# A change to a kernel

A Trainium2 kernel in raw Bass. Each change is traced through the code before it is run; then its result is given, and at the end why.

## The inputs

The reference program's inputs, by name, type and shape:

~~~text
x: float32 [16, 128, 256]
ctx_2048: float32 [16, 128, 256]
g_xattn: float32 [2]
g_ffn: float32 [2]
L0_xattn_time_decay: float32 [256]
L0_xattn_time_first: float32 [256]
L0_ffn_W_q: float32 [256, 128]
L0_ffn_keys: float32 [2, 64, 64]
L0_ffn_down_embed: float32 [512, 256]
L0_ffn_up_embed: float32 [512, 256]
L0_ffn_gate_w: float32 [256, 1024]
L0_ffn_up_w: float32 [256, 1024]
L0_ffn_down_w: float32 [1024, 256]
L1_xattn_Wq: float32 [256, 256]
L1_xattn_Wg: float32 [256, 256]
L1_xattn_bg: float32 [256]
L1_xattn_Wkv: float32 [512, 256]
L1_xattn_Wo: float32 [256, 256]
L1_ffn_expert_bias: float32 [8]
L1_ffn_gate_w: float32 [8, 256]
L1_ffn_w1: float32 [8, 128, 256]
L1_ffn_w2: float32 [8, 256, 128]
L1_ffn_w3: float32 [8, 128, 256]
L1_ffn_sw1: float32 [128, 256]
L1_ffn_sw2: float32 [256, 128]
L1_ffn_sw3: float32 [128, 256]
~~~

## The kernel

This version passes the check below. Parts that the changes do not touch are left out, as marked.

~~~python
from contextlib import ExitStack
import concourse.bass as bass
from concourse import mybir
ALU = mybir.AluOpType
ACT = mybir.ActivationFunctionType
F32 = mybir.dt.float32
F32R = mybir.dt.float32r
BF16 = mybir.dt.bfloat16
U32 = mybir.dt.uint32
AX_X = mybir.AxisListType.X
P = 128
NSEQ = 16
D = 256
C = D // P
GT = 4
GN = GT * P
NG = NSEQ // GT
NK = 64
TOPK = 8
NEXP = 512
EC = NEXP // P
HEADS = 16
HD = D // HEADS
HC = HEADS // C
KVW = P + HC
IC = 1024 // P
NE = 8
LN_EPS = 1e-5
Z_EPS = 1e-6
U_MOST = 60.0
LOWEST = -3.0e38
BANKS = 6
FIRST_MAINS = 3
GROUPS = [range(FIRST_MAINS), range(FIRST_MAINS, NG)]
TILES = NG * GT
def most_blocks(tiles):
    return (2 * P * tiles + NE * (P - 1)) // P
GROUP_BLOCKS = [most_blocks(len(mains) * GT) for mains in GROUPS]
GROUP_PAIRS = [(n + 1) // 2 for n in GROUP_BLOCKS]
PAIRS = sum(GROUP_PAIRS)
SENDS = 8
RESULTS = 6
ROW = D + 1
OUT_ROWS = 2 * P * TILES
LATER = KVW + TOPK * TOPK + C + (2 + C) * NE + TOPK + C * P + 4 * NK + NE * GT + GT + max(GROUP_BLOCKS) + P + 2 * TILES
PAD = P + 1
MAIN_FIRST = [0, 4, 8, 12]
WKV_FIRST = [0, 8, 4, 12]
MLP_UNITS = IC + EC
LAG = 3
RING = LAG + 1
UP = 2 * D
PEER_UP = D
UPS = IC * UP + EC * PEER_UP
def block_cols(w):
    return PEER_UP if w >= IC else UP
def block_at(w):
    return min(w, IC) * UP + max(w - IC, 0) * PEER_UP
def group_of(main):
    return 0 if main < FIRST_MAINS else 1
def pair_of(n):
    return (0, n) if n < GROUP_PAIRS[0] else (1, n - GROUP_PAIRS[0])
def pair_blocks(n):
    grp, i = pair_of(n)
    return min(2, GROUP_BLOCKS[grp] - 2 * i)
def steps(text):
    out = []
    for item in text.split(","):
        kind, g, *which = item.split()
        out += [(kind, int(g), int(part)) for part in which]
    return out
START = """wkv_in 0 0, setup 0 0, wkv_in 0 1, wkv_in 1 0, wkv_in 0 2, split 0 0, wkv_out 0 0, wkv_in 1 1, wkv_out 0 1, wkv_in 1 2,
    wkv_out 0 2 3, split 0 1, kv 0 0, wkv_out 0 4 5, kv 0 1, wkv_out 1 0, wkv_out 0 6 7, x_stats 0 0, wkv_out 1 1, mlp_in 0 0 1,
    wkv_out 1 2, mlp_in 0 2, wkv_out 1 3 4"""
PLAN = {
    ("mlp", 0): {
        1: "wkv_out 1 5, casts 0 0",
        2: "wkv_out 1 6 7, x_stats 1 0, kv 0 2",
        3: "route_in 0 1, kv 0 3, route_in 0 2, kv 0 4, route 0 0, wkv_in 2 0",
        4: "route 0 1, wkv_in 2 1, route 0 2 3, wkv_in 2 2",
        5: "route 0 4 5 6",
        6: "route 0 7 8, wkv_out 2 0",
        7: "wkv_out 2 1",
        8: "peer_in 0 0, wkv_out 2 2 3",
        9: "wkv_out 2 4 5, kv 1 0",
        10: "wkv_out 2 6 7, x_stats 2 0, kv 1 1",
        11: "mlp_in 1 0, kv 1 2",
        12: "mlp_in 1 1",
        13: "mlp 0 14 15, mlp_in 1 2, route_in 1 1 2",
    },
    ("mlp", 1): {
        1: "mlp_out 0 0, kv 1 3 4, route 1 0, kv 2 0",
        2: "route 1 1 2 3, kv 2 1",
        3: "route 1 4, wkv_in 3 0, kv 2 2",
        4: "route 1 5, wkv_in 3 1, kv 2 3",
        5: "wkv_in 3 2, route 1 6 7, kv 2 4",
        6: "route 1 8, wkv_out 3 0 1",
        7: "wkv_out 3 2 3",
        8: "peer_in 1 0, wkv_out 3 4 5",
        9: "kv 3 0",
        10: "wkv_out 3 6 7, x_stats 3 0, kv 3 1",
        11: "kv 3 2 3, mlp_in 2 0",
        12: "kv 3 4, clear 0 0, mlp_in 2 1",
        13: "mlp_in 2 2, route_in 2 1, mlp 1 14 15, route_in 2 2, route_in 3 1 2, qg 0 0 1",
    },
    ("mlp", 2): {
# ... lines 107 to 136 left out
LAST = """mlp_out 3 0, attn_in 3 0, shared 0 0 1, shared 1 0, shared 2 0, attn_in 3 1, shared 1 1, shared 2 1,
# ... lines 138 to 142 left out
SCHED = steps(START)
for f in range(NG):
    for part in range(1, MLP_UNITS + 2):
# ... lines 146 to 150 left out
        if part in PLAN[("mlp", f)]:
            SCHED += steps(PLAN[("mlp", f)][part])
SCHED += steps(LAST)
APPLY = {"wkv_in": 1, "route_in": 1, "attn_in": 1, "moe_in": 1, "mlp_in": 0}
TRANSPOSE = {kind: part + 1 for kind, part in APPLY.items()}
DEN_SCALE = {(0, 0): 0, (0, 1): 1, (1, 0): 0, (1, 1): 2}
NORM_ACT = {("wkv_in", 1), ("mlp_in", 0)}
XN_ORDER = {s[:2]: n for n, s in enumerate(s for s in SCHED if APPLY.get(s[0]) == s[2])}
SPLIT_ORDER = {s: n for n, s in enumerate(s for s in XN_ORDER if s[0] == "mlp_in")}
STATS = ("wkv_in", "x_stats", "attn_in", "moe_in")
STATS_ORDER = {s[:2]: n for n, s in enumerate(s for s in SCHED if s[0] in STATS and s[2] == 0)}
XN_COUNT = {s: sum(1 for r, m in XN_ORDER.items() if m <= n and (r in NORM_ACT) == (s in NORM_ACT))
            for s, n in XN_ORDER.items()}
ALL_UNITS = [("mlp", f, u) for f in range(NG) for u in range(MLP_UNITS)]
ROUTE_TURN = {s[1]: n for n, s in enumerate(s for s in SCHED if s[0] == "route" and s[2] == 2)}
HID_TURN = {s: n + 1 for n, s in enumerate(s for s in ALL_UNITS if s[2] >= IC)}
def wkv_seqs(g):
    return [WKV_FIRST[g] + t for t in range(GT)]
def route_seqs(g):
    return [2 * g, 2 * g + 1, 2 * g + 8, 2 * g + 9]
def main_seqs(f):
    return [MAIN_FIRST[f] + t for t in range(GT)]
def build(nc, io):
    with ExitStack() as ctx:
        def sb(name, shape, dt=F32):
            return ctx.enter_context(nc.sbuf_tensor(name, shape, dt))
        def sem(name):
            return ctx.enter_context(nc.semaphore(name))
        ring = [ctx.enter_context(nc.psum_tensor(f"ring{k}", [P, GN], F32)) for k in range(BANKS)]
        acc = [ctx.enter_context(nc.psum_tensor(f"acc{k}", [P, 2, D], F32)) for k in range(2)]
        x_nat = sb("x_nat", [P, NSEQ, D])
        kv_sum = sb("kv_sum", [P, NSEQ, C * KVW])
# ... lines 183 to 190 left out
        def const(width):
            at[0] += width
            return later[:, at[0] - width:at[0]]
        head_mask = const(KVW)
# ... lines 195 to 209 left out
        with nc.sbuf_tensor("ax_l", [P, C, GN], F32R) as ax_l:
# ... lines 211 to 216 left out
        with nc.sbuf_tensor("qg_h", [P, C, UP], F32R) as qg_h:
            pass
        wkv = sb("wkv", [P, C, 2 * D])
# ... lines 220 to 222 left out
        with nc.sbuf_tensor("qg_l", [P, C, UP], F32R) as qg_l:
# ... lines 224 to 259 left out
        k_e = [sb(f"k_e{k}", [P, D]) for k in range(2)]
        k_r = [sb(f"k_r{k}", [P, D]) for k in range(2)]
        v_x = [sb(f"v_x{k}", [P, C, KVW]) for k in range(2)]
        xt_h = sb("xt_h", [P, C, GN], F32R)
        xt_l = sb("xt_l", [P, C, GN], F32R)
        with nc.sbuf_tensor("ax_h", [P, C, GN], F32R) as ax_h:
# ... lines 266 to 307 left out
        with nc.sbuf_tensor("up_h", [P, UPS], F32R) as up_h:
# ... lines 309 to 311 left out
        x_rows = [nc.dram_tensor(f"x_rows{grp}", (n * P, ROW), F32, kind="Internal").ap()
                  for grp, n in enumerate(GROUP_BLOCKS)]
        y_rows = nc.dram_tensor("y_rows", (OUT_ROWS, D), F32, kind="Internal").ap()
# ... lines 315 to 335 left out
        later_loaded = sem("later_loaded")
# ... lines 337 to 342 left out
        ctx_loaded = [sem(f"ctx_loaded{g}") for g in range(NG)]
# ... lines 344 to 354 left out
        ev_ready = sem("ev_ready")
        first_values = sem("first_values")
        scanned = sem("scanned")
        own_scaled = sem("own_scaled")
        past_added = sem("past_added")
        recip_ready = sem("recip_ready")
        den_scaled = sem("den_scaled")
        den_ready = sem("den_ready")
        y_ready = sem("y_ready")
        k_ready = sem("k_ready")
        diff_ready = sem("diff_ready")
        exp_ready = sem("exp_ready")
        routes_ready = sem("routes_ready")
        exps_high = sem("exps_high")
# ... lines 369 to 396 left out
        def block_source(w):
            return io["w_mlp"][w] if w < IC else io["w_peer"][w - IC]
        place = {}
        last_xt_read = {}
        def full(eng, key):
            k, n = place[key]
            eng.wait_ge(bank_full[k], n)
            return ring[k]
        def freed(eng, key):
            k, n = place[key]
            eng.wait_ge(bank_free[k], n)
        def weigh_values(eng, g, c):
            ee_a, v = ee_a_of[g], v_of[g]
            eng.wait_ge(ctx_loaded[g], 16 * C)
            freed(eng, (("wkv_in", g), "T", c))
            va = ee_a[c][:, :, :].rearrange("p s (t j) -> p s t j", t=GT)[:, :, :, 1:]
            return eng.tensor_tensor(va[:, 0], va[:, 1], v[c][:, :].rearrange("p (t j) -> p t j", t=GT), ALU.mult)
        def by_token(words):
            return words.rearrange("p (t j) -> p t j", t=GT)[:, :, 1:]
        def past_of(g, c, s):
            return ee_b_of[g][c][:, s, :].rearrange("p (t j) -> p t j", t=GT)[:, :, 0:P]
        def add_past(eng, g, c, s):
            own = by_token(ee_a_of[g][c][:, s, :])
            return eng.scalar_tensor_tensor(own, own, own_weight[:, c:c + 1], past_of(g, c, s), ALU.mult, ALU.add)
        def last_stats(step, seqs):
            if step in STATS_ORDER:
                return STATS_ORDER[step]
            return max(STATS_ORDER[("x_stats", g)] for g in range(NG) if set(seqs) & set(wkv_seqs(g)))
        def step_seqs(step):
            return (main_seqs(step[1]) if step[0] in ("mlp_in", "attn_in", "moe_in") else
                    route_seqs(step[1]) if step[0] == "route_in" else wkv_seqs(step[1]))
        def shifted(step):
            return any(last_stats(s, step_seqs(s)) == STATS_ORDER[step] or
                       s[0] != "wkv_in" and step[0] == "x_stats" and set(step_seqs(s)) & set(wkv_seqs(step[1]))
                       for s in NORM_ACT)
        def free_sem(key):
            return bank_free[place[key][0]]
        def unit_of(f, u):
            return f * MLP_UNITS + u
        def hidden_made(eng, n):
            kind, f, u = ALL_UNITS[n]
            if ALL_UNITS[n] in HID_TURN:
                eng.wait_ge(hid_ready, HID_TURN[ALL_UNITS[n]])
            else:
                freed(eng, ((kind, f), "B", u))
        def sent(eng, grp):
            for k in range(SENDS):
                done = sum(1 for g in range(GROUPS[grp][-1] + 1) for n in range(2 * GT) if (g * 2 * GT + n) % SENDS == k)
                eng.wait_ge(row_sent[k], 16 * done)
        def y_done(eng, n):
            for k in range(RESULTS):
                blocks = sum(pair_blocks(m) for m in range(k, n, RESULTS))
                if blocks:
                    eng.wait_ge(y_sent[k], 16 * blocks)
        def fetch_tile(eng, t):
            y_done(eng, PAIRS)
            if t >= 2:
                eng.wait_ge(y_added, 1)
            rows = slice(((NG - 1) * GT + t) * 2 * P, ((NG - 1) * GT + t + 1) * 2 * P)
            eng.dma_start(tile_homes[t // 2][:, t % 2, :, :],
                          y_rows[rows].rearrange("(a p) d -> p a d", p=P)).then_inc(tile_back[t], 16)
        def by_seq(words):
            return words.rearrange("p (a j h) -> p a h j", a=2, h=2)
        def halves(words):
            return words.rearrange("p (a h j) -> p a h j", a=2, h=2)
        def load_rows(eng, g, b):
            eng.dma_start(x_nat[:, b:b + 2, :], io["x"][b:b + 2].rearrange("b p d -> p b d")).then_inc(x_loaded[g], 16)
        def xt_wait(eng, n):
            if n > 0:
                k, turn = place[last_xt_read[n - 1]]
                eng.wait_ge(bank_full[k], turn)
# ... lines 468 to 472 left out
        def _(pe):
            uses = [0]
            def open_bank(key):
                k, n = uses[0] % BANKS, uses[0] // BANKS + 1
                uses[0] += 1
                place[key] = (k, n)
                if n > 1:
                    pe.wait_ge(bank_free[k], n - 1)
                return ring[k]
            def close_bank(key, last):
                last.then_inc(bank_full[place[key][0]], 1)
            def transpose_xn(step):
                n = XN_ORDER[step]
                pe.wait_ge(xn_scaled if step in NORM_ACT else xn_ready, XN_COUNT[step])
                for c in range(C):
                    key = (step, "T", c)
                    bank = open_bank(key)
                    for t in range(GT):
                        last = pe.transpose(bank[:, t * P:(t + 1) * P], xn[n % 2][:, t, c * P:(c + 1) * P], ident)
                    close_bank(key, last)
            def three_pass(out, wh, wl, xh, xl, first, final):
                pe.matmul(out, wl, xh, start=first, stop=False, skip_group_check=True)
                pe.matmul(out, wh, xl, start=False, stop=False, skip_group_check=True)
                return pe.matmul(out, wh, xh, start=False, stop=final, skip_group_check=True)
            def block_up(step, name, u, place_of):
                key = (step, name, u)
                bank = open_bank(key)
                first = block_at(u)
                for c in range(C):
                    cols = slice(first + place_of(c) * P, first + (place_of(c) + 1) * P)
                    last = three_pass(bank[:, :], up_h[:, cols], up_l[:, cols], xt_h[:, c, :], xt_l[:, c, :],
                                      c == 0, c == C - 1)
                close_bank(key, last)
                return key
            def down(f, u):
                n = unit_of(f, u)
                if u == 0 and f > 0:
                    pe.wait_ge(acc_free, 2 * f)
                hidden_made(pe, n)
                final = u == MLP_UNITS - 1
                for t in range(GT):
                    tok = slice(t * P, (t + 1) * P)
                    last = pe.matmul(acc[t // 2][:, t % 2, :], act_s[n % RING][:, tok], w_down[:, u, :],
                                     start=u == 0 and t % 2 == 0, stop=final, skip_group_check=True)
                last.then_inc(down_done, 1)
            def shared_down(step, g):
                pe.wait_ge(shared_ready, g + 1)
                for p in range(2):
                    key = (step, "S", p)
                    bank = open_bank(key)
                    for t in range(2):
                        tok = slice((2 * p + t) * P, (2 * p + t + 1) * P)
                        last = pe.matmul(bank[:, t * D:(t + 1) * D], hid_shared[g][:, tok], w_shared_down, start=t == 0,
                                         stop=True, skip_group_check=True)
                    close_bank(key, last)
            def transpose_blocks(n):
                pe.wait_ge(blocks_loaded[n % 4], 16 * (n // 4 + 1))
                key = (("blk", n), "T")
                bank = open_bank(key)
                for c in range(C):
                    for j in range(pair_blocks(n)):
                        last = pe.transpose(bank[:, (c * 2 + j) * P:(c * 2 + j + 1) * P],
                                            x_blocks[n % 4][:, j, c * P:(c + 1) * P], ident)
                close_bank(key, last)
            def block_expert(n, j):
                grp, i = pair_of(n)
                return pe.value_load(block_e[0:1, grp, 2 * i + j:2 * i + j + 1], min_val=0, max_val=NE - 1)
            def block_ups(n, experts):
                freed(pe, (("blk", n), "T"))
                key = (("blk", n), "U")
                bank = open_bank(key)
                for j, e in enumerate(experts):
                    for c in range(C):
                        last = pe.matmul(bank[:, j * 2 * P:(j + 1) * 2 * P], x_block_t[n % 2][:, c, j * P:(j + 1) * P],
                                         up_e[:, bass.ds(e * UP + c * 2 * P, 2 * P)], start=c == 0, stop=c == C - 1)
                close_bank(key, last)
            def transpose_hidden(n):
                freed(pe, (("blk", n), "U"))
                key = (("blk", n), "H")
                bank = open_bank(key)
                for j in range(pair_blocks(n)):
                    last = pe.transpose(bank[:, j * P:(j + 1) * P], hid_blocks[n % 2][:, j * P:(j + 1) * P], ident)
                close_bank(key, last)
            def block_downs(n, experts):
                freed(pe, (("blk", n), "H"))
                key = (("blk", n), "D")
                bank = open_bank(key)
                for j, e in enumerate(experts):
                    last = pe.matmul(bank[:, j * D:(j + 1) * D], hid_block_t[n % 2][:, j * P:(j + 1) * P],
                                     w_down[:, bass.ds(e, 1), :].rearrange("p u d -> p (u d)"), start=True, stop=True)
                close_bank(key, last)
            def spread(step, name, k):
                key = (step, name)
                bank = open_bank(key)
                pe.matmul(bank[:, :], sel_exps[:, k, :], exps_t_l[:, :], start=True, stop=False)
                last = pe.matmul(bank[:, :], sel_exps[:, k, :], exps_t_h[:, :], start=False, stop=True)
                close_bank(key, last)
            pe.wait_ge(small_loaded, 16)
            first_use = set()
            experts = {}
            def once(name, sem, n):
                if name not in first_use:
                    first_use.add(name)
                    pe.wait_ge(sem, n)
            for kind, g, part in SCHED:
# ... lines 578 to 588 left out
                            last = pe.transpose(bank[:, (t * C + c) * P:(t * C + c + 1) * P],
                                                by_token(ee_a[c][:, 0, :])[:, 2 * p + t, :], ident)
                    close_bank(key, last)
                elif kind == "kv":
                    t = part
                    v = v_of[g]
                    once("wkv", wkv_loaded, 16)
                    once("pool_setup", pool_setup, 1)
                    if t == 0:
                        pe.wait_ge(ctx_loaded[g], 16 * C)
                    if t < GT:
                        key = (step, "K", t)
                        bank = open_bank(key)
                        for c in range(C):
                            last = pe.matmul(bank[:, :], v[c][:, t * P:(t + 1) * P], wkv[:, c, :],
                                             start=(c == 0), stop=(c == C - 1))
                        close_bank(key, last)
                    if t >= 1:
                        n = g * GT + t - 1
                        pe.wait_ge(k_ready, n + 1)
                        key = (step, "V", t - 1)
                        bank = open_bank(key)
                        for c in range(C):
                            last = pe.matmul(bank[:, c * KVW:(c + 1) * KVW], k_e[n % 2][:, c * P:(c + 1) * P],
                                             v_x[n % 2][:, c, :], start=True, stop=True)
                        close_bank(key, last)
                elif kind == "route" and part == 0:
                    once("later", later_loaded, 16)
                    for c in range(C):
# ... lines 618 to 674 left out
                elif kind == "attn":
# ... lines 676 to 698 left out
                    elif part < 8:
                        t = part - 4
                        if t == 0:
                            pe.wait_ge(qf_ready, C * (g + 1))
                        b = main_seqs(g)[t]
                        key = (step, "AT", t)
                        bank = open_bank(key)
# ... lines 706 to 780 left out
        def _(act):
            def split_high(w):
                first, cols = block_at(w), block_cols(w)
                act.wait_ge(stage_loaded[w % 2], 32 * (w // 2 + 1))
                act.activation(up_h[:, first:first + cols], stage[w % 2][:, 0:cols], ACT.Copy).then_inc(wsplit_h, 1)
            def cast_consts():
                act.wait_ge(later_loaded, 16)
                act.wait_ge(sel_loaded, 48)
                act.activation(key_iota[:, :, :].rearrange("p a b -> p (a b)"), key_iota_f, ACT.Copy)
                act.activation(rank_w[:, :], rank_f, ACT.Copy)
                act.activation(bias_g[:, :], bg_cols, ACT.Copy, scale=0.5)
                act.wait_ge(pool_setup, 1)
                act.activation(identb[:, :], ident, ACT.Copy)
                act.activation(sel_picks[:, :, :].rearrange("k c p -> k (c p)"), sel_picks_f, ACT.Copy)
                act.activation(sel_exps[:, :, :].rearrange("k c p -> k (c p)"), sel_exps_f,
                               ACT.Copy).then_inc(casts_ready, 1)
# ... lines 797 to 805 left out
            for kind, g, part in SCHED:
# ... lines 807 to 829 left out
                elif kind == "wkv_in" and part == 2:
# ... lines 831 to 835 left out
                    for c in range(C):
                        bank = full(act, (step, "T", c))
                        act.activation(by_token(ee_a[c][:, 1, :]), bank[:, :].rearrange("p (t s) -> p t s", t=GT), ACT.Exp,
                                       bias=bias_a[:, c:c + 1]).then_inc(free_sem((step, "T", c)), 1)
                elif kind == "wkv_out" and part in (2, 4):
                    c = part // 2 - 1
                    act.wait_ge(scanned, C * g + c + 1)
                    own = by_token(ee_a[c][:, 0, :])
                    act.activation(own, own, ACT.Copy, scale=own_weight[:, c:c + 1]).then_inc(own_scaled, 1)
                elif kind == "kv" and part < GT:
                    t = part
                    n = g * GT + t
                    bank = full(act, (step, "K", t))
                    if n >= 2:
                        prev = divmod(n - 2, GT)
                        full(act, (("kv", prev[0]), "V", prev[1]))
                    act.activation(k_e[n % 2][:, :], bank[:, 0:D], ACT.Exp)
                    act.activation(k_r[n % 2][:, :], bank[:, 0:D], ACT.Relu)
                    act.activation(v_x[n % 2][:, :, 0:P], bank[:, D:].rearrange("p (c m) -> p c m", c=C),
                                   ACT.Copy).then_inc(free_sem((step, "K", t)), 1)
                elif kind == "split":
                    split_high(part)
                elif kind == "casts" and part == 0:
                    cast_consts()
                elif kind == "route_in" and part == 2:
                    for c in range(C):
                        bank = full(act, (step, "T", c))
                        act.activation(rx_of[g][c], bank[:, :], ACT.Copy).then_inc(free_sem((step, "T", c)), 1)
                elif kind == "route" and part == 0:
                    bank = full(act, (step, "Q"))
                    if g > 1:
                        act.wait_ge(routes_ready, ROUTE_TURN[g - 2] + 1)
                    act.activation(logits_of[g % 2][:, :, :].rearrange("p a b -> p (a b)"), bank[:, :], ACT.Copy).then_inc(free_sem((step, "Q")), 1)
                elif kind == "route" and part == 1:
                    bank = full(act, (step, "R"))
                    act.activation(logits_of[g % 2][:, :, :].rearrange("p a b -> p (a b)"), bank[:, :],
                                   ACT.Copy).then_inc(free_sem((step, "R")), 1)
                elif kind == "route" and part == 4:
                    act.wait_ge(diff_ready, ROUTE_TURN[g] + 1)
                    act.activation(pair_d[:, :, :], pair_d[:, :, :], ACT.Exp)
                    act.activation(exps[:, g, :, 0:TOPK + NK], exps[:, g, :, 0:TOPK + NK], ACT.Exp).then_inc(exp_ready, 1)
                elif kind == "mlp_in" and part == 2:
                    xt_wait(act, SPLIT_ORDER[step])
                    for c in range(C):
                        bank = full(act, (step, "T", c))
                        act.activation(xt_h[:, c, :], bank[:, :], ACT.Copy).then_inc(high_ready, 1)
                elif kind == "qg":
                    act.wait_ge(attn_loaded, 32)
                    full(act, (("kv", NG - 1), "K", GT - 1))
                    act.activation(qg_h[:, part, :], wqg[:, part, :], ACT.Copy).then_inc(qg_high, 1)
                elif kind == "attn_in" and part == 2:
                    for c in range(C):
                        bank = full(act, (step, "T", c))
                        act.activation(ax_h[:, c, :], bank[:, :], ACT.Copy).then_inc(attn_high, 1)
                elif kind == "moe_in" and part == 2:
                    for c in range(C):
                        bank = full(act, (step, "T", c))
                        act.activation(xt_f[:, c, :], bank[:, :], ACT.Copy).then_inc(free_sem((step, "T", c)), 1)
                elif kind == "attn" and part < 2:
                    c = part
# ... lines 896 to 900 left out
                    act.activation(er_s[:, 0, :], bank[:, :], ACT.Exp)
                    act.activation(er_s[:, 1, :], bank[:, :], ACT.Relu).then_inc(free_sem((step, "Q", c)), 1)
                elif kind == "attn" and part < 4:
                    c = part - 2
# ... lines 905 to 908 left out
                    act.activation(gate_t[:, c, :], bank[:, :], ACT.Tanh, bias=bias_g[:, c:c + 1],
                                   scale=0.5).then_inc(free_sem((step, "G", c)), 1)
                elif kind == "moe" and part == 0:
                    bank = full(act, (step, "S"))
# ... lines 913 to 917 left out
                                   ACT.Copy).then_inc(free_sem((("peer_in", g), "PT")), 1)
# ... lines 919 to 988 left out
        def _(dve):
            links = [0]
            def link(ins):
                links[0] += 1
                ins.then_inc(dve_link, 1)
                dve.wait_ge(dve_link, links[0])
            def free(key, ins):
                ins.then_inc(free_sem(key), 1)
                freed(dve, key)
            def moments(step, seqs):
                n = STATS_ORDER[step] % 2
                kept = mean_rstd[:, seqs[0]:seqs[0] + GT, :] if step[0] == "x_stats" else mv[:, n, :, :]
                for t, b in enumerate(seqs):
                    last = dve.bn_stats(stats[:, n, t, :], x_nat[:, b, :])
                link(last)
                for t in range(GT):
                    last = dve.bn_aggr(kept[:, t, :], stats[:, n, t, :])
                link(last)
                if shifted(step):
                    dve.tensor_scalar(minus_mean[:, n, :], kept[:, :, 0], -1.0, None, ALU.mult)
                dve.tensor_scalar(var_eps[:, n, :], kept[:, :, 1], LN_EPS, None, ALU.add).then_inc(var_ready, 1)
# ... lines 1010 to 1023 left out
            def residual(out, bank, gate):
                return dve.scalar_tensor_tensor(out, bank, gates[:, gate:gate + 1], out, ALU.mult, ALU.add)
            for kind, g, part in SCHED:
# ... lines 1027 to 1047 left out
                elif kind == "wkv_out" and part < 6:
                    if part < 2:
                        c = part
                        freed(dve, (("wkv_in", g), "T", c))
                        for s in (1, 0):
                            if s == 0 and (g > 0 or c > 0):
                                dve.wait_ge(ev_ready, C * g + c)
                            last = dve.tensor_tensor_scan(ee_b[c][:, s, :], decay[:, c, :], ee_a[c][:, s, :], 0.0,
                                                          ALU.mult, ALU.add)
# ... lines 1057 to 1069 left out
                elif step == ("wkv_in", 0) and part == 2:
                    weigh_values(dve, 0, 0).then_inc(first_values, 1)
                    dve.wait_ge(first_values, 1)
                elif kind == "wkv_out":
                    p = part - 6
                    bank = full(dve, (step, "Y", p))
                    b = seqs[2 * p]
                    free((step, "Y", p), residual(x_nat[:, b:b + 2, :].rearrange("p t d -> p (t d)"), bank[:, :], 0))
                elif kind == "kv":
                    t = part
                    if t < GT:
                        n = g * GT + t
                        freed(dve, (step, "K", t))
                        dve.scalar_tensor_tensor(k_e[n % 2][:, :], k_e[n % 2][:, :], 1.0, k_r[n % 2][:, :], ALU.min,
                                                 ALU.add).then_inc(k_ready, 1)
                    if t > 0:
                        bank = full(dve, (step, "V", t - 1))
                        if g == 0:
                            dve.wait_ge(later_loaded, 16)
                        free((step, "V", t - 1), dve.tensor_tensor(
                            kv_sum[:, seqs[t - 1], :].rearrange("p (c m) -> p c m", c=C),
                            bank[:, 0:C * KVW].rearrange("p (c m) -> p c m", c=C),
                            head_mask.unsqueeze(1).broadcast_to([P, C, KVW]), ALU.mult))
                elif kind == "route" and part == 2:
                    freed(dve, (step, "R"))
                    for r in range(8):
# ... lines 1096 to 1106 left out
                elif kind == "route" and part == 4:
# ... lines 1108 to 1113 left out
                    dve.tensor_tensor(exps[:, g, :, TOPK:TOPK + NK], logits[:, 4:8, :],
                                      top_v[:, 4:8, 0:1].broadcast_to([P, 4, NK]), ALU.subtract).then_inc(diff_ready, 1)
                    dve.wait_ge(diff_ready, ROUTE_TURN[g] + 1)
                elif kind == "route" and part == 5:
# ... lines 1118 to 1174 left out
                                      ALU.subtract).then_inc(free_sem((("peer_in", g), "ET")), 1)
# ... lines 1176 to 1364 left out
        def _(pool):
            def split_low(w):
                first, cols = block_at(w), block_cols(w)
                low = up_l[:, first:first + cols]
                pool.wait_ge(wsplit_h, w + 1)
                pool.tensor_tensor(low, stage[w % 2][:, 0:cols], up_h[:, first:first + cols].bitcast(F32),
                                   ALU.subtract).then_inc(wsplit_l, 1)
# ... lines 1372 to 1384 left out
            for kind, g, part in SCHED:
# ... lines 1386 to 1400 left out
                        pool.tensor_tensor(moved, minus_mean[:, n % 2, :], out, ALU.mult).then_inc(rstd_ready, 1)
                    else:
                        pool.tensor_tensor(out, var_eps[:, n % 2, :], minus_half[:, :], ALU.pow).then_inc(rstd_ready, 1)
                elif kind == "wkv_in" and part == 2:
                    for c in range(g == 0, C):
                        weigh_values(pool, g, c).then_inc(ev_ready, 1)
                elif kind == "wkv_out" and part < 3:
                    for c in range(C):
                        if DEN_SCALE.get((g, c)) == part:
                            den = by_token(ee_a[c][:, 1, :])
                            pool.wait_ge(den_scaled, C * g + c + 1)
                            pool.tensor_tensor(den, den, past_of(g, c, 1), ALU.add).then_inc(den_ready, 1)
                elif kind == "wkv_out" and part in (3, 5):
                    c = part // 2 - 1
                    y = by_token(ee_a[c][:, 0, :])
                    pool.wait_ge(own_scaled, C * g + c + 1)
                    pool.tensor_tensor(y, y, past_of(g, c, 0), ALU.add).then_inc(past_added, 1)
                    pool.wait_ge(past_added, C * g + c + 1)
                    pool.wait_ge(recip_ready, C * g + c + 1)
                    pool.tensor_tensor(y, y, by_token(ee_a[c][:, 1, :]), ALU.mult).then_inc(y_ready, 1)
                elif kind == "split":
                    split_low(part)
                elif kind == "qg":
                    pool.wait_ge(qg_high, part + 1)
                    pool.tensor_tensor(qg_l[:, part, :], wqg[:, part, :], qg_h[:, part, :].bitcast(F32),
                                       ALU.subtract).then_inc(qg_low, 1)
                elif kind == "clear":
                    pool.wait_ge(k_ready, NSEQ)
                    pool.memset(spare_row[:, 0:D], 0.0)
                    pool.iota(spare_row[:, D:].bitcast(U32), [[0, 1]], base=OUT_ROWS,
                              channel_multiplier=1).then_inc(zeros_ready, 1)
# ... lines 1432 to 1451 left out
        def _(sp):
            def load_x(g):
                for p in range(2):
                    b = wkv_seqs(g)[2 * p]
                    load_rows(sp, g, b)
            def load_block(w):
                if w >= MLP_UNITS:
                    return
                if w >= 2:
                    sp.wait_ge(wsplit_l, w - 1)
                cols = block_cols(w)
                sp.dma_start(stage[w % 2][:, 0:cols], block_source(w)[:, 0:cols]).then_inc(stage_loaded[w % 2], 16)
                sp.dma_start(w_down[:, w, :], block_source(w)[:, cols:]).then_inc(stage_loaded[w % 2], 16)
            def load_ctx(g):
                for c in range(C):
                    sp.dma_start(v_of[g][c][:, :], io["ctx_t"][g, :, c, :]).then_inc(ctx_loaded[g], 16)
            def load_pair(n):
                if n >= PAIRS:
                    return
                grp, i = pair_of(n)
                sent(sp, grp)
                if n >= 4:
                    full(sp, (("blk", n - 4), "T"))
                    sp.wait_ge(home_ready, n - 3)
                wide = pair_blocks(n)
                sp.dma_start(x_blocks[n % 4][:, 0:wide, :],
                             x_rows[grp][i * 2 * P:(i * 2 + wide) * P].rearrange("(j p) d -> p j d", p=P)).then_inc(
                    blocks_loaded[n % 4], 16)
            load_rows(sp, 0, wkv_seqs(0)[0])
            load_ctx(0)
            load_x(1)
            sp.dma_start(wkv[:, :, :], io["wkv"]).then_inc(wkv_loaded, 16)
            load_ctx(1)
            load_block(0)
            load_block(1)
            sp.dma_start(later[:, :], io["later"]).then_inc(later_loaded, 16)
            for dst, name in ((key_iota_f, "key_iota"), (sel_picks_f, "sel_picks"), (sel_exps_f, "sel_exps")):
                sp.dma_start(dst, io[name]).then_inc(sel_loaded, 16)
            load_x(2)
            load_x(3)
            stores = 0
            for kind, g, part in SCHED:
                step = (kind, g)
                if step == ("kv", 0) and part == GT:
                    sp.wait_ge(first_values, 1)
                    sp.wait_ge(ev_ready, C - 1)
                    full(sp, (step, "K", GT - 1))
                    load_ctx(2)
                elif step == ("kv", 1) and part == GT:
                    sp.wait_ge(ev_ready, C * 2 - 1)
                    full(sp, (step, "K", GT - 1))
                    load_ctx(3)
# ... lines 1504 to 1507 left out
                elif kind == "clear":
                    sp.wait_ge(zeros_ready, 1)
                    for grp, n in enumerate(GROUP_BLOCKS):
                        sp.dma_start(x_rows[grp].rearrange("(n p) d -> p n d", p=P),
                                     spare_row.unsqueeze(1).broadcast_to([P, n, ROW])).then_inc(rows_cleared, 16)
                    sp.wait_ge(wsplit_l, MLP_UNITS)
                    sp.dma_start(stage[0][:, :], io["w_moe"][0][:, 0:UP]).then_inc(shared_loaded, 16)
                    sp.dma_start(w_shared_down, io["w_moe"][0][:, UP:]).then_inc(shared_loaded, 16)
                elif kind == "expert":
                    e = part
                    sp.wait_ge(down_done, unit_of(NG - 1, e) + 1)
                    sp.dma_start(up_e[:, e * UP:(e + 1) * UP], io["w_moe"][1 + e][:, 0:UP]).then_inc(experts_loaded, 16)
                    sp.dma_start(w_down[:, e, :], io["w_moe"][1 + e][:, UP:]).then_inc(experts_loaded, 16)
# ... lines 1521 to 1544 left out
def kernel(**inputs):
# ... lines 1546 to 1549 left out
    def chunked(w):
        return np.ascontiguousarray(w.reshape(-1, P, w.shape[-1]).transpose(1, 0, 2))
    def blocks(ups, down):
        up = np.stack(ups).reshape(len(ups), C, P, -1, P).transpose(3, 2, 1, 0, 4)
        return np.concatenate([up.reshape(-1, P, C * len(ups) * P), down.reshape(-1, P, D)], 2)
    def everywhere(v):
        return np.ascontiguousarray(np.broadcast_to(v, (P,) + v.shape))
    ctx_t = a["ctx_2048"].transpose(2, 0, 1)
    ctx_g = np.stack([ctx_t[:, wkv_seqs(g), :].reshape(C, P, GN).transpose(1, 0, 2) for g in range(NG)])
    keys = a["L0_ffn_keys"]
# ... lines 1560 to 1576 left out
    arrays = {
# ... lines 1578 to 1582 left out
        "later": np.concatenate([
# ... lines 1584 to 1586 left out
            everywhere(np.tile(np.minimum(np.arange(GT, dtype=f32), 1), NE)),
# ... lines 1588 to 1603 left out
    for name, v in arrays.items():
        v = np.ascontiguousarray(v)
        feeds[f"in_{name}"] = v
        io[name] = nc.dram_tensor(f"in_{name}", v.shape, mybir.dt.from_np(v.dtype), kind="ExternalInput").ap()
    io["out"] = nc.dram_tensor("out_x", (NSEQ, P, D), F32, kind="ExternalOutput").ap()
# ... lines 1609 to 1612 left out
~~~

## The check

Each version is built for the chip and then run in the instruction-level simulator with its race detector on. The run must end, and the outputs must be finite and agree with the reference within bounds. A version can fail by a data race, a semaphore race, a deadlock, NaN or inf, wrong values, a read of memory that it has not written, or a refusal by the build. The simulator fills memory that was never written with NaN and refuses most reads of bytes that still belong to an earlier tile. The race detector takes semaphore waits and drains, with what follows from them, as order. Queue order serves between TensorE's matmuls and transposes, except in the row-tile case below; on another engine it does not order a compute instruction's write after an earlier compute instruction's read, whatever the distance. It also counts as data races, when nothing orders them, two engines on one PSUM bank and 32-partition quadrant, reads included; two matmuls from different row tiles of one tiling mode into one bank and quadrant; and two Pool instructions in which different Q7 cores both read or both write the same 16 partitions, the cores being counted from each operand's start partition. A wait on an engine's compute instruction covers its earlier compute instructions. Most reads of SBUF or PSUM bytes last written under another tensor's name are refused, padding included.

## Change 1, to the kernel above

~~~diff
--- before.py
+++ after.py
@@ -69,38 +69,40 @@
         kind, g, *which = item.split()
         out += [(kind, int(g), int(part)) for part in which]
     return out
-START = """wkv_in 0 0, setup 0 0, wkv_in 0 1, wkv_in 1 0, wkv_in 0 2, split 0 0, wkv_out 0 0, wkv_in 1 1, wkv_out 0 1, wkv_in 1 2,
-    wkv_out 0 2 3, split 0 1, kv 0 0, wkv_out 0 4 5, kv 0 1, wkv_out 1 0, wkv_out 0 6 7, x_stats 0 0, wkv_out 1 1, mlp_in 0 0 1,
-    wkv_out 1 2, mlp_in 0 2, wkv_out 1 3 4"""
+START = """wkv_in 0 0, setup 0 0, wkv_in 0 1, wkv_in 1 0, wkv_in 0 2, kv_k 0 0, kv_e 0 0, wkv_out 0 0, wkv_in 1 1, kv_k 0 1,
+    wkv_out 0 1, wkv_in 1 2, wkv_out 0 2, kv_e 0 1, kv_v 0 0, kv_c 0 0, wkv_out 0 3 4, kv_k 0 2, kv_e 0 2, wkv_in 1 3,
+    wkv_out 0 5, kv_v 0 1, kv_c 0 1, wkv_in 1 4, split 0 0, kv_k 0 3, kv_e 0 3, kv_v 0 2, kv_c 0 2, wkv_out 1 0,
+    wkv_out 0 6 7, kv_k 1 0, kv_e 1 0, kv_v 0 3, kv_c 0 3, x_stats 0 0, split 0 1, wkv_out 1 1, kv_k 1 1 2,
+    mlp_in 0 0 1, kv_v 1 0, wkv_out 1 2, mlp_in 0 2, kv_c 1 0, kv_e 1 1, wkv_out 1 3 4"""
 PLAN = {
     ("mlp", 0): {
-        1: "wkv_out 1 5, casts 0 0",
-        2: "wkv_out 1 6 7, x_stats 1 0, kv 0 2",
-        3: "route_in 0 1, kv 0 3, route_in 0 2, kv 0 4, route 0 0, wkv_in 2 0",
-        4: "route 0 1, wkv_in 2 1, route 0 2 3, wkv_in 2 2",
+        1: "kv_v 1 1, wkv_out 1 5, casts 0 0, kv_e 1 2, kv_c 1 1",
+        2: "wkv_out 1 6 7, x_stats 1 0",
+        3: "kv_v 1 2, kv_c 1 2, route_in 0 1 2, route 0 0, wkv_in 2 0",
+        4: "route 0 1, wkv_in 2 1, route 0 2 3, wkv_in 2 2 3 4",
         5: "route 0 4 5 6",
         6: "route 0 7 8, wkv_out 2 0",
         7: "wkv_out 2 1",
-        8: "peer_in 0 0, wkv_out 2 2 3",
-        9: "wkv_out 2 4 5, kv 1 0",
-        10: "wkv_out 2 6 7, x_stats 2 0, kv 1 1",
-        11: "mlp_in 1 0, kv 1 2",
-        12: "mlp_in 1 1",
+        8: "kv_k 1 3, kv_e 1 3, peer_in 0 0, kv_v 1 3, kv_c 1 3, wkv_out 2 2 3",
+        9: "wkv_out 2 4 5",
+        10: "wkv_out 2 6 7, x_stats 2 0, kv_m 0 0 1 2 3",
+        11: "mlp_in 1 0, kv_m 1 0 1",
+        12: "mlp_in 1 1, kv_m 1 2 3",
         13: "mlp 0 14 15, mlp_in 1 2, route_in 1 1 2",
     },
     ("mlp", 1): {
-        1: "mlp_out 0 0, kv 1 3 4, route 1 0, kv 2 0",
-        2: "route 1 1 2 3, kv 2 1",
-        3: "route 1 4, wkv_in 3 0, kv 2 2",
-        4: "route 1 5, wkv_in 3 1, kv 2 3",
-        5: "wkv_in 3 2, route 1 6 7, kv 2 4",
+        1: "mlp_out 0 0, route 1 0, kv_k 2 0, kv_e 2 0",
+        2: "route 1 1 2 3, kv_k 2 1, kv_v 2 0, kv_c 2 0, kv_e 2 1",
+        3: "route 1 4, wkv_in 3 0, kv_k 2 2, kv_v 2 1, kv_c 2 1, kv_e 2 2",
+        4: "route 1 5, wkv_in 3 1, kv_k 2 3, kv_v 2 2, kv_c 2 2, kv_e 2 3",
+        5: "wkv_in 3 2 3 4, route 1 6 7, kv_v 2 3, kv_c 2 3",
         6: "route 1 8, wkv_out 3 0 1",
-        7: "wkv_out 3 2 3",
-        8: "peer_in 1 0, wkv_out 3 4 5",
-        9: "kv 3 0",
-        10: "wkv_out 3 6 7, x_stats 3 0, kv 3 1",
-        11: "kv 3 2 3, mlp_in 2 0",
-        12: "kv 3 4, clear 0 0, mlp_in 2 1",
+        7: "wkv_out 3 2 3, kv_k 3 0, kv_e 3 0",
+        8: "peer_in 1 0, wkv_out 3 4 5, kv_k 3 1, kv_v 3 0, kv_c 3 0, kv_e 3 1",
+        9: "kv_k 3 2, kv_v 3 1, kv_c 3 1, kv_e 3 2, kv_m 2 0 1 2 3",
+        10: "wkv_out 3 6 7, x_stats 3 0, kv_k 3 3, kv_v 3 2, kv_c 3 2, kv_e 3 3",
+        11: "kv_v 3 3, kv_c 3 3, mlp_in 2 0",
+        12: "clear 0 0, kv_m 3 0 1 2 3, mlp_in 2 1",
         13: "mlp_in 2 2, route_in 2 1, mlp 1 14 15, route_in 2 2, route_in 3 1 2, qg 0 0 1",
     },
     ("mlp", 2): {
@@ -153,6 +155,7 @@
 SCHED += steps(LAST)
 APPLY = {"wkv_in": 1, "route_in": 1, "attn_in": 1, "moe_in": 1, "mlp_in": 0}
 TRANSPOSE = {kind: part + 1 for kind, part in APPLY.items()}
+OPEN_GROUPS = (0, 1)
 DEN_SCALE = {(0, 0): 0, (0, 1): 1, (1, 0): 0, (1, 1): 2}
 NORM_ACT = {("wkv_in", 1), ("mlp_in", 0)}
 XN_ORDER = {s[:2]: n for n, s in enumerate(s for s in SCHED if APPLY.get(s[0]) == s[2])}
@@ -362,6 +365,9 @@
         den_ready = sem("den_ready")
         y_ready = sem("y_ready")
         k_ready = sem("k_ready")
+        k_negative = sem("k_negative")
+        k_parts = sem("k_parts")
+        kv_masked = sem("kv_masked")
         diff_ready = sem("diff_ready")
         exp_ready = sem("exp_ready")
         routes_ready = sem("routes_ready")
@@ -415,6 +421,9 @@
             return words.rearrange("p (t j) -> p t j", t=GT)[:, :, 1:]
         def past_of(g, c, s):
             return ee_b_of[g][c][:, s, :].rearrange("p (t j) -> p t j", t=GT)[:, :, 0:P]
+        def k_made(eng, n):
+            opened = len(OPEN_GROUPS) * GT
+            eng.wait_ge(k_parts if n < opened else k_ready, n + 1 if n < opened else n + 1 - opened)
         def add_past(eng, g, c, s):
             own = by_token(ee_a_of[g][c][:, s, :])
             return eng.scalar_tensor_tensor(own, own, own_weight[:, c:c + 1], past_of(g, c, s), ALU.mult, ALU.add)
@@ -589,29 +598,30 @@
                             last = pe.transpose(bank[:, (t * C + c) * P:(t * C + c + 1) * P],
                                                 by_token(ee_a[c][:, 0, :])[:, 2 * p + t, :], ident)
                     close_bank(key, last)
-                elif kind == "kv":
+                elif kind == "kv_k":
                     t = part
                     v = v_of[g]
                     once("wkv", wkv_loaded, 16)
+                    pe.wait_ge(ctx_loaded[g], 16 * C)
+                    key = (step, "K", t)
+                    bank = open_bank(key)
+                    for c in range(C):
+                        last = pe.matmul(bank[:, :], v[c][:, t * P:(t + 1) * P], wkv[:, c, :],
+                                         start=(c == 0), stop=(c == C - 1))
+                    close_bank(key, last)
+                elif kind == "kv_v":
+                    n = g * GT + part
                     once("pool_setup", pool_setup, 1)
-                    if t == 0:
-                        pe.wait_ge(ctx_loaded[g], 16 * C)
-                    if t < GT:
-                        key = (step, "K", t)
-                        bank = open_bank(key)
-                        for c in range(C):
-                            last = pe.matmul(bank[:, :], v[c][:, t * P:(t + 1) * P], wkv[:, c, :],
-                                             start=(c == 0), stop=(c == C - 1))
-                        close_bank(key, last)
-                    if t >= 1:
-                        n = g * GT + t - 1
-                        pe.wait_ge(k_ready, n + 1)
-                        key = (step, "V", t - 1)
-                        bank = open_bank(key)
-                        for c in range(C):
-                            last = pe.matmul(bank[:, c * KVW:(c + 1) * KVW], k_e[n % 2][:, c * P:(c + 1) * P],
-                                             v_x[n % 2][:, c, :], start=True, stop=True)
-                        close_bank(key, last)
+                    k_made(pe, n)
+                    key = (step, "V", part)
+                    bank = open_bank(key)
+                    keys = (k_e, k_r) if g in OPEN_GROUPS else (k_e,)
+                    for c in range(C):
+                        for m, rows in enumerate(keys):
+                            last = pe.matmul(bank[:, c * KVW:(c + 1) * KVW], rows[n % 2][:, c * P:(c + 1) * P],
+                                             v_x[n % 2][:, c, :], start=m == 0, stop=m == len(keys) - 1,
+                                             skip_group_check=True)
+                    close_bank(key, last)
                 elif kind == "route" and part == 0:
                     once("later", later_loaded, 16)
                     for c in range(C):
@@ -699,6 +709,7 @@
                     elif part < 8:
                         t = part - 4
                         if t == 0:
+                            once("kv_sum", kv_masked, NSEQ)
                             pe.wait_ge(qf_ready, C * (g + 1))
                         b = main_seqs(g)[t]
                         key = (step, "AT", t)
@@ -842,17 +853,23 @@
                     act.wait_ge(scanned, C * g + c + 1)
                     own = by_token(ee_a[c][:, 0, :])
                     act.activation(own, own, ACT.Copy, scale=own_weight[:, c:c + 1]).then_inc(own_scaled, 1)
-                elif kind == "kv" and part < GT:
-                    t = part
-                    n = g * GT + t
-                    bank = full(act, (step, "K", t))
+                elif kind == "kv_e":
+                    n = g * GT + part
+                    key = (("kv_k", g), "K", part)
+                    bank = full(act, key)
                     if n >= 2:
                         prev = divmod(n - 2, GT)
-                        full(act, (("kv", prev[0]), "V", prev[1]))
-                    act.activation(k_e[n % 2][:, :], bank[:, 0:D], ACT.Exp)
+                        full(act, (("kv_v", prev[0]), "V", prev[1]))
+                    act.activation(k_e[n % 2][:, :], bank[:, 0:D], ACT.Relu, scale=-1.0).then_inc(k_negative, 1)
                     act.activation(k_r[n % 2][:, :], bank[:, 0:D], ACT.Relu)
                     act.activation(v_x[n % 2][:, :, 0:P], bank[:, D:].rearrange("p (c m) -> p c m", c=C),
-                                   ACT.Copy).then_inc(free_sem((step, "K", t)), 1)
+                                   ACT.Copy).then_inc(free_sem(key), 1)
+                    act.wait_ge(k_negative, n + 1)
+                    act.activation(k_e[n % 2][:, :], k_e[n % 2][:, :], ACT.Exp, scale=-1.0).then_inc(k_parts, 1)
+                elif kind == "kv_c":
+                    key = (("kv_v", g), "V", part)
+                    bank = full(act, key)
+                    act.activation(kv_sum[:, wkv_seqs(g)[part], :], bank[:, 0:C * KVW], ACT.Copy).then_inc(free_sem(key), 1)
                 elif kind == "split":
                     split_high(part)
                 elif kind == "casts" and part == 0:
@@ -881,7 +898,7 @@
                         act.activation(xt_h[:, c, :], bank[:, :], ACT.Copy).then_inc(high_ready, 1)
                 elif kind == "qg":
                     act.wait_ge(attn_loaded, 32)
-                    full(act, (("kv", NG - 1), "K", GT - 1))
+                    full(act, (("kv_k", NG - 1), "K", GT - 1))
                     act.activation(qg_h[:, part, :], wqg[:, part, :], ACT.Copy).then_inc(qg_high, 1)
                 elif kind == "attn_in" and part == 2:
                     for c in range(C):
@@ -1075,21 +1092,6 @@
                     bank = full(dve, (step, "Y", p))
                     b = seqs[2 * p]
                     free((step, "Y", p), residual(x_nat[:, b:b + 2, :].rearrange("p t d -> p (t d)"), bank[:, :], 0))
-                elif kind == "kv":
-                    t = part
-                    if t < GT:
-                        n = g * GT + t
-                        freed(dve, (step, "K", t))
-                        dve.scalar_tensor_tensor(k_e[n % 2][:, :], k_e[n % 2][:, :], 1.0, k_r[n % 2][:, :], ALU.min,
-                                                 ALU.add).then_inc(k_ready, 1)
-                    if t > 0:
-                        bank = full(dve, (step, "V", t - 1))
-                        if g == 0:
-                            dve.wait_ge(later_loaded, 16)
-                        free((step, "V", t - 1), dve.tensor_tensor(
-                            kv_sum[:, seqs[t - 1], :].rearrange("p (c m) -> p c m", c=C),
-                            bank[:, 0:C * KVW].rearrange("p (c m) -> p c m", c=C),
-                            head_mask.unsqueeze(1).broadcast_to([P, C, KVW]), ALU.mult))
                 elif kind == "route" and part == 2:
                     freed(dve, (step, "R"))
                     for r in range(8):
@@ -1401,20 +1403,33 @@
                         pool.tensor_tensor(moved, minus_mean[:, n % 2, :], out, ALU.mult).then_inc(rstd_ready, 1)
                     else:
                         pool.tensor_tensor(out, var_eps[:, n % 2, :], minus_half[:, :], ALU.pow).then_inc(rstd_ready, 1)
-                elif kind == "wkv_in" and part == 2:
-                    for c in range(g == 0, C):
-                        weigh_values(pool, g, c).then_inc(ev_ready, 1)
-                elif kind == "wkv_out" and part < 3:
+                elif kind == "wkv_in" and (part == 2 and g == 0 or part > 2):
+                    weigh_values(pool, g, C - 1 if g == 0 else part - 3).then_inc(ev_ready, 1)
+                elif kind == "kv_e" and g not in OPEN_GROUPS:
+                    n = g * GT + part
+                    pool.wait_ge(k_parts, n + 1)
+                    pool.tensor_tensor(k_e[n % 2][:, :], k_e[n % 2][:, :], k_r[n % 2][:, :], ALU.add).then_inc(k_ready, 1)
+                elif kind == "kv_m":
+                    if g == 0 and part == 0:
+                        pool.wait_ge(later_loaded, 16)
+                    freed(pool, (("kv_v", g), "V", part))
+                    rows = kv_sum[:, wkv_seqs(g)[part], :].rearrange("p (c m) -> p c m", c=C)
+                    pool.tensor_tensor(rows, rows, head_mask.unsqueeze(1).broadcast_to([P, C, KVW]),
+                                       ALU.mult).then_inc(kv_masked, 1)
+                elif kind == "wkv_out" and part in (0, 1, 2, 4):
                     for c in range(C):
                         if DEN_SCALE.get((g, c)) == part:
                             den = by_token(ee_a[c][:, 1, :])
                             pool.wait_ge(den_scaled, C * g + c + 1)
                             pool.tensor_tensor(den, den, past_of(g, c, 1), ALU.add).then_inc(den_ready, 1)
+                    if part >= 2:
+                        c = part // 2 - 1
+                        y = by_token(ee_a[c][:, 0, :])
+                        pool.wait_ge(own_scaled, C * g + c + 1)
+                        pool.tensor_tensor(y, y, past_of(g, c, 0), ALU.add).then_inc(past_added, 1)
                 elif kind == "wkv_out" and part in (3, 5):
                     c = part // 2 - 1
                     y = by_token(ee_a[c][:, 0, :])
-                    pool.wait_ge(own_scaled, C * g + c + 1)
-                    pool.tensor_tensor(y, y, past_of(g, c, 0), ALU.add).then_inc(past_added, 1)
                     pool.wait_ge(past_added, C * g + c + 1)
                     pool.wait_ge(recip_ready, C * g + c + 1)
                     pool.tensor_tensor(y, y, by_token(ee_a[c][:, 1, :]), ALU.mult).then_inc(y_ready, 1)
@@ -1425,7 +1440,7 @@
                     pool.tensor_tensor(qg_l[:, part, :], wqg[:, part, :], qg_h[:, part, :].bitcast(F32),
                                        ALU.subtract).then_inc(qg_low, 1)
                 elif kind == "clear":
-                    pool.wait_ge(k_ready, NSEQ)
+                    pool.wait_ge(k_parts, NSEQ)
                     pool.memset(spare_row[:, 0:D], 0.0)
                     pool.iota(spare_row[:, D:].bitcast(U32), [[0, 1]], base=OUT_ROWS,
                               channel_multiplier=1).then_inc(zeros_ready, 1)
@@ -1492,12 +1507,12 @@
             stores = 0
             for kind, g, part in SCHED:
                 step = (kind, g)
-                if step == ("kv", 0) and part == GT:
+                if step == ("kv_k", 0) and part == GT - 1:
                     sp.wait_ge(first_values, 1)
                     sp.wait_ge(ev_ready, C - 1)
                     full(sp, (step, "K", GT - 1))
                     load_ctx(2)
-                elif step == ("kv", 1) and part == GT:
+                elif step == ("kv_k", 1) and part == GT - 1:
                     sp.wait_ge(ev_ready, C * 2 - 1)
                     full(sp, (step, "K", GT - 1))
                     load_ctx(3)
~~~

### Trace

1. Hunks in order.
 - START and PLAN split `kv` into `kv_k`, `kv_e`, `kv_v`, `kv_c`, `kv_m`, and add `wkv_in` parts 3 and 4.
 - `OPEN_GROUPS = (0, 1)`; semaphores `k_negative`, `k_parts`, `kv_masked`; helper `k_made`.
 - PE: K and V banks under new keys; in groups 0 and 1, V takes two matmuls per column block. `attn` waits on `kv_masked`.
 - ACT: new arithmetic on `k_e`, and a copy of the V bank into `kv_sum`. The `qg` key is renamed.
 - DVE: the `kv` block goes, with its waits on K frees, V fulls and `later_loaded`.
 - Pool: `weigh_values` per part, the `k_e + k_r` add for groups 2 and 3, the mask on `kv_sum`, an earlier `past_added`, and `k_parts` in `clear`.
 - SP: the triggers of `load_ctx(2)` and `load_ctx(3)`.

2. Is the arithmetic the same? The old value is min(exp k, 1) + relu k. The new `k_e` is relu(-k), then exp(-relu(-k)) = exp(min(k, 0)), which equals min(exp k, 1). `k_r` is relu k. Groups 0 and 1 sum the two products in PSUM; groups 2 and 3 add on Pool first. Both are equal by linearity, and the exponent never exceeds 0.

3. Do the PSUM bits hold? For c=0, `start=m == 0` clears the bank's bits and overwrites columns 0:KVW; m=1 adds. For c=1, start clears the bank's bits again, c=0's included, but nothing adds to c=0 afterwards. The Trainium skill's PSUM page says `first_mm` clears bits, not data, so c=0's sum survives. KVW = 128 + 8 = 136, so 272 columns fit in 512.

4. ACT chain for slot n%2. The first Relu increments `k_negative`; the in-place Exp comes after `act.wait_ge(k_negative, n + 1)`. The `kv_e` order is 0 0..3, 1 0..3, 2 0..3, 3 0..3, so the counts match n. `k_parts` n+1 covers the earlier `k_r` and `v_x` writes. `k_made` gives PE `k_parts` n+1 for n<8 and `k_ready` n-7 after: n=0 waits 1, n=7 waits 8, n=8 waits `k_ready` 1, n=15 waits 8. Pool makes exactly 8 `k_ready` increments.

5. WAR on the slots: `kv_e` n waits for V n-2. n=2 needs V 0 0, earlier in START; n=6 needs V 1 0, in START; n=7 needs V 1 1, in part 1; n=8 needs V 1 2, in part 3; n=15 needs V 3 1, in part 9 of mlp 1. All precede. For n≥8, V n started after Pool's `k_ready`, so ACT's next write to that slot also follows Pool's read.

6. Can the ring stall? Uses in START: T 0,1; K00 2; K01 3; T 4,5; V00 6 on bank 0; K02 7; V01 8 on bank 2, freed by `kv_e 0 0`; K03 9 on bank 3, freed by `kv_e 0 1`; V02 10; Y 11,12; K10 13; V03 14; K11 15; K12 16 on bank 4, freed by `kv_c 0 2`; mlp_in T 17,18; V10 19 on bank 1, freed by `kv_e 1 0`. The first A would be use 20 on bank 2, freed by `kv_c 0 3`. The first B, use 21 on bank 3, needs K11's free, from `kv_e 1 1` in START. Use 22 on bank 4 needs `kv_e 1 2` of part 1, whose only V need is V10. No cycle among the printed items.

7. `kv_sum`: ACT writes it and frees the V bank with the same instruction; Pool's `freed(pool, (("kv_v", g), "V", part))` orders the in-place mask. Each Pool mask increments `kv_masked`; PE waits for 16 once before the first AT. All sixteen `kv_m` items stand in mlp 0 and mlp 1. Operands are SBUF, as GpSimd needs, and all begin at partition 0.

8. `weigh_values`: `ev_ready` is 1 after (0,1), 2 and 3 after `wkv_in 1 3` and `1 4`, then 4,5 and 6,7. DVE's `dve.wait_ge(ev_ready, C * g + c)` asks 1, 2, 3, ... as before. SP's `load_ctx(2)` still waits `first_values`, `ev_ready` 1 and K 0 3 full; `load_ctx(3)` waits 3 and K 1 3.

9. `past_added` moves to parts 2 and 4. ACT's `own_scaled` for those parts needs only `scanned`, set from part 0 or 1. Pool at `wkv_out 1 2` does the denominator first, as before. Parts 3 and 5 still wait on `past_added` and `recip_ready` before the multiply.

10. Did DVE lose its order behind `later_loaded`? Its route part 2 starts with `freed(dve, (step, "R"))`; ACT frees R after PE's bank, and PE waited `once("later", later_loaded, 16)` at route part 0. That closes route. Earlier DVE work includes the `wkv_out 0 6` residual, which reads `gates`; the definition of `gates` is left out, so no finding rests on it. Pool's mask has its own wait.

11. PE's own `pool_setup` wait now stands before V, not before K. PE still waits before reading columns P:KVW. A setup write confined to those columns is disjoint; the setup lines are left out.

12. `clear` formerly waited `k_ready` 16, and `k_ready` now ends at 8, so the change was needed. What does `k_parts` 16 cover? It covers K 3 3, ACT's work to n=15, and V 14 through `kv_c 3 2`, hence Pool's add for n=14. It does not cover Pool's add for n=15, which reads `k_e[1]` and `k_r[1]`; Pool queue order would not serve there. That would be a race only if `spare_row` lies on those bytes. Its definition is left out. The old wait did not cover V 14's read of `k_e[0]`, so `spare_row` over that slot is unlikely. A buffer dead after K 3 3, such as the context values, would be fully covered.

13. `qg` waits for K 3 3 under the new key, so `wkv` is dead before `qg_h` is written. Whether unprinted handlers react to `wkv_in` part 3 or 4 cannot be read; the printed ones compare exact parts.

14. Weighing: no printed line gives a fault. The riskiest new access is Pool's in-place mask of `kv_sum`, closed by the V-bank free before it and by `once("kv_sum", kv_masked, NSEQ)` after it. Remaining doubt sits in `spare_row`, `gates` and the setup writes, where a data race would show first. The forecast is a pass.

Verdict before the run: it passes the check (chance of passing: 70 in 100).

### Result

The version passed the check. It also gave the right result on a Trainium2 chip.

## Why change 1 passed

A near version deadlocked:

~~~text
DeadlockException: Deadlock detected!
simulate(): machine quiescent with 8 timeline(s) still parked — deadlock:
  Core 0: PL waits for an instruction of its own.
  Core 0: PL is stuck at I-6421 (EventSemaphore, just before kernel.py:1435): past_added (Sem139) is 0 and must be >= 1. PL I-6424 (TensorTensor, kernel.py:1429) would add 1, but comes 2 instructions after this wait, on the same engine; 3 more instructions would add to it.
  Core 0: ACT is stuck at I-3681 (Activation, kernel.py:825): scanned (Sem137) is 2 and must be >= 3. DVE I-4662 (TensorScalarPtr, kernel.py:1072) would add 1, but DVE is stuck at it; 5 more instructions would add to it.
[cut]
~~~

From that version to this one:

~~~diff
--- before.py
+++ after.py
@@ -1417,5 +1417,5 @@
                     pool.tensor_tensor(rows, rows, head_mask.unsqueeze(1).broadcast_to([P, C, KVW]),
                                        ALU.mult).then_inc(kv_masked, 1)
-                elif kind == "wkv_out" and part < 3:
+                elif kind == "wkv_out" and part in (0, 1, 2, 4):
                     for c in range(C):
                         if DEN_SCALE.get((g, c)) == part:
@@ -1423,9 +1423,9 @@
                             pool.wait_ge(den_scaled, C * g + c + 1)
                             pool.tensor_tensor(den, den, past_of(g, c, 1), ALU.add).then_inc(den_ready, 1)
-                elif kind == "wkv_out" and part in (2, 4):
-                    c = part // 2 - 1
-                    y = by_token(ee_a[c][:, 0, :])
-                    pool.wait_ge(own_scaled, C * g + c + 1)
-                    pool.tensor_tensor(y, y, past_of(g, c, 0), ALU.add).then_inc(past_added, 1)
+                    if part >= 2:
+                        c = part // 2 - 1
+                        y = by_token(ee_a[c][:, 0, :])
+                        pool.wait_ge(own_scaled, C * g + c + 1)
+                        pool.tensor_tensor(y, y, past_of(g, c, 0), ALU.add).then_inc(past_added, 1)
                 elif kind == "wkv_out" and part in (3, 5):
                     c = part // 2 - 1
~~~

The fragile place is Pool's `elif` chain for `wkv_out`. The change moves the `past_added` add from parts 3 and 5 to parts 2 and 4, while part 2 also carries a denominator add through `DEN_SCALE` (1, 1). What keeps it right is `elif kind == "wkv_out" and part in (0, 1, 2, 4):` with `if part >= 2:` nested inside. Part 2 then does any denominator add and afterwards raises `past_added` to 2g+1, which part 3 waits for; part 4 raises it to 2g+2 for part 5.

In the near version `part < 3` took part 2 first, so `elif kind == "wkv_out" and part in (2, 4):` could only run for part 4. At group 0, part 3, Pool waits for `past_added` 1 while it is 0. The message says the next adder is I-6424, behind that wait on the same engine, with three more. That makes four adds, one per group, where the code needs eight. The deciding rule is in the code: the first true branch of an `elif` chain runs alone. The message adds that Pool waits on an instruction of its own. ACT's wait on `scanned` 3 is likely downstream, since DVE is itself stuck at I-4662.

The trace in hindsight. The forecast was right. Step 9 decided it: it placed the adds at parts 2 and 4, kept the denominator first at `wkv_out 1 2`, and kept the waits at 3 and 5. It did not test which branch takes part 2, or count `past_added` to 8, so the near miss is only partly covered. No step that the verdict rests on proves false; step 13's remark that the printed `wkv_in` handlers compare exact parts overlooks Pool's new branch, which tests `part > 2` and takes parts 3 and 4 on purpose. Step 9's source of `scanned`, step 6's first B and use 21, and parts of steps 10 to 13 (`gates`, setup writes, `spare_row`, unprinted handlers) rested on left-out lines. The pass settles those doubts for the simulator; the chip gave the right result too.

To carry over. When a semaphore-raising instruction moves to another schedule part in an `elif` chain, check that no earlier branch already takes that part, and count the increments that really get issued before each wait on the same engine.
